# A change to a kernel

A Trainium2 kernel in raw Bass. Each change is traced through the code before it is run; then its result is given, and at the end why.

## The inputs

From the reference program:

~~~python
kernel_name = 'mk_macaron_d2_jaxref_r8_ab7d76'
~~~

The reference program's inputs, by name, type and shape:

~~~text
L0_attn_x: float32 [4, 1024, 256]
L0_attn_Wq: float32 [256, 256]
L0_attn_bq: float32 [256]
L0_attn_Wk: float32 [256, 256]
L0_attn_bk: float32 [256]
L0_attn_Wv: float32 [256, 256]
L0_attn_bv: float32 [256]
L0_attn_Wo: float32 [256, 256]
L0_attn_bo: float32 [256]
L0_ffn_w_router: float32 [256, 16]
L0_ffn_we1: float32 [16, 256, 128]
L0_ffn_we3: float32 [16, 256, 128]
L0_ffn_we2: float32 [16, 128, 256]
L0_ffn_ws1: float32 [256, 512]
L0_ffn_ws3: float32 [256, 512]
L0_ffn_ws2: float32 [512, 256]
L1_attn_Wq: float32 [256, 256]
L1_attn_Wk: float32 [256, 256]
L1_attn_Wv: float32 [256, 256]
L1_attn_Wp: float32 [256, 256]
L1_ffn_lut: float32 [16]
L1_ffn_gate_idx: int32 [688, 256]
L1_ffn_up_idx: int32 [688, 256]
L1_ffn_down_idx: int32 [256, 688]
~~~

## The kernel

This version passes the check below. Parts that the changes do not touch are left out, as marked.

~~~python
import concourse.bass as bass
from concourse import mybir
from contextlib import ExitStack
import itertools
ALU = mybir.AluOpType
ACT = mybir.ActivationFunctionType
AX = mybir.AxisListType
F32 = mybir.dt.float32
F32R = mybir.dt.float32r
BF16 = mybir.dt.bfloat16
I32 = mybir.dt.int32
P = 128
TOK = 4096
D = 256
KD = D // P
TILE = 512
SUB = TILE // P
TILES = TOK // TILE
# ... lines 19 to 21 left out
def wait_alone(engine, sem, value, passed):
    engine.wait_ge(sem, value)
    engine.sem_inc(passed, 1)
HEADS = 16
HD = D // HEADS
SEQ = 1024
BATCH = TOK // SEQ
QT = SEQ // P
VW = 32
BIG = -1e30
QUAD = P // VW
QUADS = HEADS // QUAD
SPLIT = 3
# ... lines 35 to 66 left out
def project_phase(nc, name, x_in, w_qkv, b_qkv, q_dram, k_dram, v_sb, consts, combine=None, lookup=None):
# ... lines 68 to 71 left out
    NQ = 4 * TILES
    with ExitStack() as ctx:
        def sb(n, shape, dt=F32):
            return ctx.enter_context(nc.sbuf_tensor(f"{name}_{n}", shape, dt))
# ... lines 76 to 78 left out
        def sem(n):
            sems.append(ctx.enter_context(nc.semaphore(f"{name}_{n}")))
            return sems[-1]
        w_raw = sb("w_raw", [P, 3, KD, D])
        w_hi = sb("w_hi", [P, 3, KD, D], F32R)
        w_lo = sb("w_lo", [P, 3, KD, D], F32R)
# ... lines 85 to 96 left out
        if biased:
            b_col = sb("b_col", [P, 4])
# ... lines 99 to 108 left out
        b_loaded = sem("b_loaded")
        w_hi_ready = sem("w_hi_ready")
# ... lines 111 to 169 left out
        v_v = v_sb[:, :].rearrange("p (b h k w) -> p b h k w", b=BATCH, h=HEADS, k=QT)
        def x_complete(engine, t):
            engine.wait_ge(x_loaded[t % RX], 16 * (t // RX + 1))
            if combine:
# ... lines 174 to 179 stand in the diff
                def load_x(t):
                    if t >= RX:
                        if combine:
                            sp.wait_ge(x_stored[t % RX], 16 * (t // RX))
                        sp.wait_ge(xn_ready, t - RX + 1)
                    sp.dma_start(x_sb[:, t % RX, :, :], x_in_v[t, :, :, :]).then_inc(x_loaded[t % RX], 16)
# ... lines 186 to 205 left out
                load_x(0)
                for n, w in enumerate(w_qkv):
                    sp.dma_start(w_raw[:, n, :, :], w.rearrange("(k p) o -> p k o", p=P)).then_inc(w_loaded, 16)
                if lookup:
                    sp.dma_start(lut_row[:, :], lut.rearrange("(a n) -> a n", a=1).to_broadcast([P, LUT])).then_inc(lut_loaded, 16)
                    load_idx(0)
                for t in range(1, RX):
# ... lines 213 to 220 stand in the diff
                    for c in range(1, CHUNKS - 1):
                        load_idx(c)
                for t in range(TILES):
# ... lines 224 to 228 left out
                    for m in range(4):
                        dram = (q_dram, k_dram)[m // 2]
                        rows = slice((m % 2) * P, (m % 2 + 1) * P)
                        sp.wait_ge(parts_ready, t * 4 + m + 1)
                        sp.dma_start(dram[t // 2, :, rows, (t % 2) * TILE:(t % 2 + 1) * TILE].rearrange("l r t -> r l t"),
# ... lines 234 to 247 left out
            def _(pool):
                def rstd_of(n):
# ... lines 250 to 258 left out
                    pool.tensor_tensor(shift[:, b, :], minus[:, :], rstd[:, b, :], ALU.mult).then_inc(shift_ready, 1)
# ... lines 260 to 272 left out
                pool.memset(pads[:, :, HD:VW], 0.0).then_inc(ones_ready, 1)
                pool.wait_ge(ones_ready, 1)
                pool.memset(pads[:, :, HD], 1.0).then_inc(ones_ready, 1)
                pool.wait_ge(ones_ready, 2)
            @block.tensor
            def _(pe):
# ... lines 279 to 290 left out
                def project(t, m):
                    if t:
                        pe.wait_ge(rest_ready, (t - 1) * 4 + m + 1)
                    n, cols = m // 2, slice((m % 2) * P, (m % 2 + 1) * P)
                    pairs = []
# ... lines 296 to 298 left out
                    chain(qk_ps[:, m, :], pairs).then_inc(qk_full, 1)
                def values(t, half):
                    if t:
                        pe.wait_ge(v_ready, (t - 1) * 2 + half + 1)
                    for s in range(2):
                        toks = slice((2 * half + s) * P, (2 * half + s + 1) * P)
                        pairs = []
# ... lines 306 to 353 left out
            def _(act):
# ... lines 355 to 363 left out
                def second(t, m):
                    act.wait_ge(rest_ready, 4 * t + m + 1)
                    act.activation(parts[:, t % 2, m, 1, :], rest[:, m % 2, :], ACT.Copy).then_inc(second_ready, 1)
# ... lines 367 to 372 left out
                def normalise(n):
                    act.wait_ge(shift_ready, n + 1)
                    if n >= 2:
                        act.wait_ge(t_full, KD * (n - 2) + KD)
                    for s in range(SUB):
                        last = act.activation(xn[:, n % 2, s, :], x_sb[:, n % RX, s, :], ACT.Identity, bias=shift[:, n % 2, s:s + 1],
                                              scale=rstd[:, n % 2, s:s + 1])
                    last.then_inc(xn_ready, 1)
                def x_hi(n, kd):
                    act.wait_ge(t_full, KD * n + kd + 1)
                    act.activation(xT_hi[:, n % 2, kd, :], t_ps[:, (KD * n + kd) % TB, :], ACT.Copy).then_inc(xh_ready, 1)
                def read_idx(c):
                    act.wait_ge(idx_loaded[idx_slot(c)], 48 if c == CHUNKS - 1 else 48 * (c + 1))
                    act.activation(idx_b[:, c * 3 * D:(c + 1) * 3 * D], idx_int[:, idx_slot(c), :], ACT.Copy).then_inc(idx_ready, 1)
                def copy_found(piece):
                    act.wait_ge(mask_used, (piece + 1) * LUT)
                    if piece >= 2:
                        act.wait_ge(found_stored[piece % 2], 16 * (piece // 2))
# ... lines 391 to 399 stand in the diff
                        read_idx(c)
                    copy_found(0)
                normalise(0)
# ... lines 403 to 406 left out
                if not combine:
                    normalise(1)
# ... lines 409 to 434 left out
            def _(dve):
# ... lines 436 to 438 left out
                def find_moments(n):
# ... lines 440 to 450 left out
                    dve.tensor_scalar(minus[:, :], moments[:, :, 0], -1.0, None, ALU.mult).then_inc(minus_ready, 1)
                def x_lo(n, kd):
                    dve.wait_ge(xh_ready, KD * n + kd + 1)
                    dve.tensor_tensor(xT_lo[:, n % 2, kd, :], t_ps[:, (KD * n + kd) % TB, :], xT_hi[:, n % 2, kd, :].bitcast(F32),
                                      ALU.subtract).then_inc(t_free, 1)
                def take_first(t, m):
# ... lines 457 to 460 left out
                    if biased:
                        dve.scalar_tensor_tensor(out=rest[:, m % 2, :], in0=qk_ps[:, m, :], scalar=b_col[:, m:m + 1], in1=one,
                                                 op0=ALU.add, op1=ALU.subtract).then_inc(rest_ready, 1)
                    else:
                        dve.tensor_tensor(rest[:, m % 2, :], qk_ps[:, m, :], one, ALU.subtract).then_inc(rest_ready, 1)
# ... lines 466 to 481 left out
                if lookup:
# ... lines 483 to 485 left out
                    for l in range(1, SPLIT):
                        dve.wait_ge(lut_step, 2 * l - 1)
                        dve.tensor_tensor(lut_rest[:, l - 1, :], lut_rest[:, l - 2, :] if l > 1 else lut_row[:, :], lut_part[:, l - 1, :],
                                          ALU.subtract).then_inc(lut_step, 1)
                        dve.wait_ge(lut_step, 2 * l)
                        dve.tensor_copy(lut_part[:, l, :], lut_rest[:, l - 1, :]).then_inc(lut_step, 1)
                    dve.wait_ge(lut_step, 2 * SPLIT - 1)
                    for k in range(0, LUT, 4):
                        wide = [P, 4, SPLIT, P]
                        dve.tensor_tensor(diag[:, k:k + 4, :, :], identb[:, :].unsqueeze(1).unsqueeze(1).to_broadcast(wide),
                                          lut_part[:, :, k:k + 4].rearrange("p l k -> p k l").unsqueeze(3).to_broadcast(wide),
# ... lines 497 to 503 stand in the diff
                        for quarter in range(4):
                            masks(half, quarter)
# ... lines 506 to 508 left out
                if biased:
                    dve.memset(ones[:, :].bitcast(F32), 1.0)
                    dve.wait_ge(bv_hi_ready, 1)
                    dve.tensor_tensor(bv_parts[:, 1, :], bv_row[:, :], bv_parts[:, 0, :].bitcast(F32), ALU.subtract)\
# ... lines 513 to 568 left out
def score_banks(quads, banks):
    last = [0] * banks
    units, turns = [], []
    at = use = 0
    def place(width):
        nonlocal at, use
        if at + width > banks:
            at = 0
# ... lines 577 to 579 left out
        at = (at + width) % banks
# ... lines 581 to 589 left out
INVERT_AFTER = (15, 19)
ROUND_AFTER = {3: 0, 15: 1, 40: 2}
PROJECT_AFTER = {17: 0, 23: 1, 29: 2, 35: 3, 41: 4}
def heads_phase(nc, name, q_dram, k_dram, v_sb, o_dram, inv_dram, x_in, x_out, w_o, b_o, consts):
    identb = consts["identb"]
    R = 3
    NQ = BATCH * QUADS
    UNITS = QUAD * QT
    PIECES = QUAD * len(STEPS)
    S = len(STEPS)
    NB = 3
# ... lines 601 to 607 stand in the diff
    scale = float(HD) ** -0.5
# ... lines 609 to 616 stand in the diff
        return TURN_AT[m][1] + 1
    def quad_over(n):
        return unit_over(UNITS * (n + 1) - 1)
    def masks_until(G):
        n, s = divmod(G, S)
        return n * len(DIAGONAL) + sum(d <= s for d in DIAGONAL)
    with ExitStack() as ctx:
        def sb(n, shape, dt=F32):
            return ctx.enter_context(nc.sbuf_tensor(f"{name}_{n}", shape, dt))
# ... lines 626 to 628 left out
        def sem(n):
            sems.append(ctx.enter_context(nc.semaphore(f"{name}_{n}")))
            return sems[-1]
        q_st = sb("q_st", [P, R, QUAD, SEQ], BF16)
        k_st = sb("k_st", [P, R, QUAD, SEQ], BF16)
        row_max = sb("row_max", [P, 2, UNITS])
        max_rest = sb("max_rest", [P, 2, UNITS])
        max_parts = sb("max_parts", [P, 2, SPLIT * UNITS], BF16)
        turned = sb("turned", [P, 2, P], BF16)
        causal = sb("causal", [P, SEQ], BF16)
        masked_s = sb("masked_s", [P, 4, SEQ], BF16)
        probs = sb("probs", [P, NR, QUAD, TILE])
        oT = sb("oT", [P, 2, TILE])
        w_raw = sb("w_raw", [P, KD, D])
        w_hi = sb("w_hi", [P, KD, D], F32R)
# ... lines 644 to 651 stand in the diff
        s_ps = ps("s_ps", [P, SB, TILE])
        st_ps = ps("st_ps", [P, NB, TILE])
        o_ps = ps("o_ps", [P, OB, TILE])
        stack_loaded = [sem(f"stack_loaded{r}") for r in range(R)]
        neg_loaded = [sem(f"neg_loaded{r}") for r in range(2)]
        o_stored = [sem(f"o_stored{r}") for r in range(2)]
# ... lines 658 to 667 left out
        pv_done = sem("pv_done")
        o_free = sem("o_free")
        w_loaded = sem("w_loaded")
# ... lines 671 to 681 stand in the diff
        lo_ready = sem("lo_ready")
        x_loaded = [sem(f"x_loaded{t}") for t in range(TILES)]
        xb_ready = sem("xb_ready")
# ... lines 685 to 690 left out
        def rows_of(t):
            batches = BATCH - 1
            b, half = divmod(t, HALVES)
            at = (b % batches * HEADS * QT * VW) + (HALVES * (b // batches) + half) * KD * TILE
            return v_sb[:, at:at + KD * TILE].rearrange("p (k t) -> p k t", k=KD)
        def x_of(t):
            if t < RX or t == TILES - 1:
                return x_sb[:, t % (TILES - 1), :, :]
# ... lines 699 to 722 stand in the diff
                    sp.dma_start(o_dram[b, quad, :, half * TILE:(half + 1) * TILE], oT[:, half, :]).then_inc(o_stored[half], 16)
                def put_max(m):
# ... lines 725 to 752 stand in the diff
                    sp.dma_start(x_of(t), x_in_v[t, :, :, :]).then_inc(x_loaded[t], 16)
                def store_x(t):
                    sp.wait_ge(y_free, 2 * t + 2)
                    sp.dma_start(x_out_v[t, :, :, :], x_of(t)).then_inc(x_stored if t else x0_stored, 16)
                def output_ahead(n):
                    b, quad = divmod(n, QUADS)
# ... lines 759 to 774 stand in the diff
                if biased:
                    sp.dma_start(b_row[:, :], b_o.rearrange("(a d) -> a d", a=1).to_broadcast([P, D])).then_inc(b_loaded, 16)
                load(2)
                put_max(0)
                for n in range(NQ):
                    if 1 <= n < NQ - 2:
# ... lines 781 to 785 left out
                    if n + 1 < NQ:
                        put_max(n + 1)
                    if n == 0:
# ... lines 789 to 807 stand in the diff
                def split_max(m):
                    p = m % 2
                    part = [max_parts[:, p, l * UNITS:(l + 1) * UNITS] for l in range(SPLIT)]
# ... lines 811 to 815 left out
                    pool.tensor_tensor(max_rest[:, p, :], row_max[:, p, :], part[0], ALU.subtract).then_inc(part_step, 1)
# ... lines 817 to 819 left out
                    pool.tensor_tensor(part[2], max_rest[:, p, :], part[1], ALU.subtract).then_inc(parts_ready, 1)
                def mask(n, s):
                    G = n * S + s
                    pool.wait_ge(exp_done, QUAD * (G + 1))
                    d = probs[:, G % NR, :, 0:P]
                    pool.affine_select(out=d, in_=d, compare_op=ALU.is_ge, fill=0.0, base=0, pattern=[[0, QUAD], [1, P]],
# ... lines 826 to 828 left out
                pool.affine_select(out=causal[:, SEQ - P:], in_=causal[:, SEQ - P:], compare_op=ALU.is_ge, fill=BIG, base=0,
                                   pattern=[[-1, P]], channel_multiplier=1).then_inc(causal_ready, 1)
                pool.wait_ge(causal_ready, 1)
# ... lines 832 to 840 stand in the diff
                    if t == 0:
                        pool.wait_ge(b_loaded, 16)
                    pool.wait_ge(x_loaded[t], 16)
                    xs = x_of(t)
                    pool.tensor_tensor(xs, xs, b_row[:, :].unsqueeze(1).to_broadcast([P, SUB, D]), ALU.add).then_inc(xb_ready, 1)
                split_max(0)
                for n in range(NQ):
                    b, quad = divmod(n, QUADS)
                    for s in DIAGONAL:
                        if s == SUB * 2 and n + 1 < NQ:
                            split_max(n + 1)
                        mask(n, s)
                        if b > 0 and quad >= QUADS - HALVES and s < KD:
# ... lines 854 to 859 left out
            def _(pe):
                def unit(g):
# ... lines 862 to 864 left out
                    if k == 0:
                        pe.wait_ge(stack_loaded[r], LOAD * (n // R + 1))
# ... lines 867 to 875 left out
                def turn_max(m):
                    at, _, over = TURN_AT[m]
# ... lines 878 to 881 left out
                def scores_t(n, s, h):
# ... lines 883 to 887 left out
                    pe.matmul(st_ps[:, v % NB, 0:w], k_st[0:ROWS, n % R, h, j * P:(j + 1) * P],
                              q_st[0:ROWS, n % R, h, first:first + w], start=True, stop=True).then_inc(st_full, 1)
                def times_v(G):
# ... lines 891 to 898 left out
                    else:
                        pe.wait_ge(exp_done, QUAD * (G + 1))
                    for h in range(QUAD):
                        at = ((n * QUAD + h) * QT + j) * VW
                        last = pe.matmul(o_ps[h * VW:(h + 1) * VW, use % OB, TILE - w:TILE], v_sb[:, at:at + VW],
                                         probs[:, G % NR, h, 0:w], start=(j == 0), stop=(s in (SUB - 1, S - 1)))
                    last.then_inc(pv_done, 1)
                def project(u):
                    t, half = divmod(u, 2)
# ... lines 908 to 924 stand in the diff
                pe.wait_ge(ones_ready, 1)
                for n in range(NQ):
                    pe.wait_ge(neg_loaded[n % 2], 16 * (n // 2 + 1))
                    due = 0
                    for s in range(S):
                        for h in range(QUAD):
                            scores_t(n, s, h)
                            p = s * QUAD + h
                            while due < PACE[p]:
                                g = (n + 1) * UNITS + LEAD + due
                                if g < NQ * UNITS:
                                    unit(g)
                                elif g == NQ * UNITS + TURN_AFTER:
# ... lines 938 to 941 left out
                            if n == NQ - 1 and p in PROJECT_AFTER:
                                project(PROJECT_AFTER[p])
                for G in range((NQ - 1) * S + max(VALUES_AFTER.values()) + 1, NQ * S):
# ... lines 945 to 948 left out
            def _(act):
                def copy_out(n, half):
                    act.wait_ge(pv_done, n * S + (SUB if half == 0 else S))
# ... lines 952 to 962 stand in the diff
                    for s, (half, j) in enumerate(STEPS):
                        G = n * S + s
# ... lines 965 to 967 left out
                        for h in range(QUAD):
                            v = G * QUAD + h
# ... lines 970 to 972 left out
                            if s * QUAD + h == COPY_AFTER[0] and n > 0:
                                copy_out(n - 1, 1)
# ... lines 975 to 985 stand in the diff
                    at = TURN_AT[m][0]
                    dve.wait_ge(s_full, turn_over(m))
# ... lines 988 to 1007 stand in the diff
                        dve.wait_ge(xb_ready, t + 1)
                    else:
                        dve.wait_ge(x_loaded[t], 16)
                    for half in range(2):
                        u = 2 * t + half
                        dve.wait_ge(y_full, u + 1)
                        xs = x_of(t)[:, 2 * half:2 * half + 2, :]
                        dve.tensor_tensor(xs, xs, s_ps[:, u % SB, :].rearrange("p (s d) -> p s d", s=2), ALU.add).then_inc(y_free, 1)
                s_banks = s_ps[:, :, :].rearrange("p b t -> p (b t)")
                dve.wait_ge(causal_ready, 1)
                for g in range(NQ * UNITS):
                    n, k = divmod(g, UNITS)
                    h, i = k // QT, QUERY_ORDER[k % QT]
                    (at, use, _), w = UNIT_AT[g], (i + 1) * P
# ... lines 1022 to 1024 left out
                    dve.tensor_tensor_reduce(out=masked_s[:, use % 4, 0:w], in0=s_banks[:, at * TILE:at * TILE + w], in1=causal[:, SEQ - w:SEQ],
# ... lines 1026 to 1028 left out
                        copy_turn(n - 1)
                    b, quad = divmod(n, QUADS)
                    if n == 2 and k == 0:
# ... lines 1032 to 1050 stand in the diff
            def _(sp):
                for s in sems:
                    sp.sem_clear(s)
def make_constants(nc, ctx):
    def sb(n, shape, dt=F32):
        return ctx.enter_context(nc.sbuf_tensor(n, shape, dt))
# ... lines 1057 to 1075 left out
def route_phase(nc, name, x_in, x_mid, xs_dram, slot_dram, w_router, experts, shared, w_hi, w_lo, rows_at, cw_at, tiles, consts, soft):
# ... lines 1077 to 1079 left out
    NC = ws1.shape[1] // P
    HB = 2
    RX = 4
    RAW = 3
# ... lines 1084 to 1089 left out
    with ExitStack() as ctx:
        def sb(n, shape, dt=F32):
            return ctx.enter_context(nc.sbuf_tensor(f"{name}_{n}", shape, dt))
# ... lines 1093 to 1095 left out
        def sem(n):
            sems.append(ctx.enter_context(nc.semaphore(f"{name}_{n}")))
            return sems[-1]
        s_hi = sb("s_hi", [P, NC, 3 * D], F32R)
        s_lo = sb("s_lo", [P, NC, 3 * D], F32R)
        w_raw = sb("w_raw", [P, RAW, 3 * D])
# ... lines 1102 to 1142 left out
        count = sb("count", [P, E])
# ... lines 1144 to 1164 left out
        w_hi_ready = sem("w_hi_ready")
# ... lines 1166 to 1207 left out
        def weight_parts(c, raw):
            gate_up = raw[:, 0:2 * D].rearrange("p (k m h) -> p m k h", k=KD, m=2)
            if c < NC:
                cols = slice(c * P, (c + 1) * P)
# ... lines 1212 to 1221 left out
        with nc.Block() as block:
            @block.sync
            def _(sp):
                def load_x(n):
                    if n >= RX:
                        sp.wait_ge(x_stored[n % RX], 16 * (n // RX))
                    sp.dma_start(x_sb[:, n % RX, :, :], x_in_v[n, :, :, :]).then_inc(x_loaded[n % RX], 16)
# ... lines 1229 to 1256 left out
                for k in range(2):
                    sp.dma_start(slot_dram[k, :].rearrange("(c p) -> p c", p=P), slot_tab[:, k, :],
                                 allow_slow_non_contiguous=True).then_inc(slots_stored, 16)
# ... lines 1260 to 1309 left out
            def _(pe):
# ... lines 1311 to 1322 left out
                def logits(n):
# ... lines 1324 to 1326 left out
                    for s in range(SUB):
                        toks = slice(s * P, (s + 1) * P)
                        pairs = [(part[:, n % 2, kd, toks], wr[:, kd, :, :].rearrange("p l e -> p (l e)"))
# ... lines 1330 to 1332 left out
                def ranks(n):
                    pe.wait_ge(chosen_ready, n + 1)
                    for s in range(SUB):
                        pairs = [(earlier[:, :], chosen[:, n % 2, s, :]), (ones[:, :], carry[:, n % 2, :])]
# ... lines 1337 to 1339 left out
                def gate_up(g):
# ... lines 1341 to 1347 left out
                    for m, (out, full) in enumerate(((g_ps, g_full), (u_ps, u_full))):
                        pairs = []
                        for kd in range(KD):
                            cols = slice((2 * kd + m) * P, (2 * kd + m + 1) * P)
                            pairs += [(s_hi[:, c, cols], xT_hi[:, t % 2, kd, :]), (s_hi[:, c, cols], xT_lo[:, t % 2, kd, :]),
                                      (s_lo[:, c, cols], xT_hi[:, t % 2, kd, :])]
                        chain(out[:, g % 2, :], pairs, True, True).then_inc(full, 1)
                def down(g):
# ... lines 1356 to 1360 left out
                    for m in range(KD):
                        cols = slice(2 * D + m * P, 2 * D + (m + 1) * P)
# ... lines 1363 to 1401 left out
            def _(act):
                def split_hi(c):
                    act.wait_ge(raw_loaded[c % RAW], raw_full(c))
                    act.activation(split_of(c)[0], w_raw[:, c % RAW, :], ACT.Copy).then_inc(w_hi_ready, 1)
                def x_hi(n, kd):
                    act.wait_ge(t_full, TURN["x", n, kd] + 1)
                    act.activation(xT_hi[:, n % 2, kd, :], t_ps[:, :], ACT.Copy).then_inc(xh_ready, 1)
# ... lines 1409 to 1445 left out
            def _(dve):
# ... lines 1447 to 1457 left out
                def normalise(n):
                    dve.wait_ge(rstd_ready, n + 1)
                    if n >= RX:
                        dve.wait_ge(scattered[n % RX], SCATTERED * (n // RX))
                    for s in range(SUB):
                        last = dve.tensor_scalar(xn[:, n % RX, s, :], x_sb[:, n % RX, s, :], moments[:, s, 0:1], rstd[:, s:s + 1],
                                                 ALU.subtract, ALU.mult)
                    last.then_inc(xn_ready, 1)
# ... lines 1466 to 1504 left out
                def locate(n):
                    b = n % 2
                    rows = slice(n * SUB, (n + 1) * SUB)
# ... lines 1508 to 1650 left out
def expert_phase(nc, name, xs_dram, ys_dram, slot_dram, w_hi, w_lo, rows_at, tiles, consts, soft):
# ... lines 1652 to 1655 left out
    RH = 3
    PE_ENGINE, SP_ENGINE = mybir.EngineType.PE, mybir.EngineType.SP
    with ExitStack() as ctx:
        def sb(n, shape, dt=F32):
            return ctx.enter_context(nc.sbuf_tensor(f"{name}_{n}", shape, dt))
# ... lines 1661 to 1663 left out
        def sem(n):
            sems.append(ctx.enter_context(nc.semaphore(f"{name}_{n}")))
            return sems[-1]
# ... lines 1667 to 1697 left out
        with nc.Block() as block:
            @block.sync
            def _(sp):
                for s in range(SLOTS):
                    if s % BATCHED == 0:
                        _, rows = nc.values_load_multi_w_load_instructions(
# ... lines 1704 to 1709 left out
            def _(pool):
# ... lines 1711 to 1716 left out
                at = rows_at[:, :, :].rearrange("p u k -> p (u k)")
# ... lines 1718 to 1733 left out
            def _(pe):
# ... lines 1735 to 1742 left out
                def gate_up(s):
# ... lines 1744 to 1747 left out
                    pairs = []
# ... lines 1749 to 1843 left out
def moe_phase(nc, name, x_in, x_mid, xs_dram, ys_dram, slot_dram, rows_at, cw_at, w_router, we1, we3, we2, ws1, ws3, ws2, consts, soft):
    with nc.sbuf_tensor(f"{name}_tiles", [P, E], F32) as tiles:
        with nc.sbuf_tensor(f"{name}_w_hi", [P, E, 3 * D], F32R) as w_hi:
            with nc.sbuf_tensor(f"{name}_w_lo", [P, E, 3 * D], F32R) as w_lo:
# ... lines 1848 to 1850 left out
def lut_phase(nc, name, x_in, x_out, w_dram, inter, consts, combine=None):
    ident, eps, neg_half = consts["ident"], consts["eps"], consts["neg_half"]
    NC = -(-inter // P)
# ... lines 1854 to 1857 left out
    RAW = 3
# ... lines 1859 to 1863 left out
        def sb(n, shape, dt=F32):
            return ctx.enter_context(nc.sbuf_tensor(f"{name}_{n}", shape, dt))
# ... lines 1866 to 1868 left out
        def sem(n):
            sems.append(ctx.enter_context(nc.semaphore(f"{name}_{n}")))
            return sems[-1]
        w_hi = sb("w_hi", [P, NC, 3 * D], F32R)
        w_lo = sb("w_lo", [P, NC, 3 * D], F32R)
        w_raw = sb("w_raw", [P, NC, 3 * D])
# ... lines 1875 to 1896 left out
        w_hi_ready = sem("w_hi_ready")
# ... lines 1898 to 1925 left out
        def rows_of(c):
            return slice(0, P) if c < FULL else lower
# ... lines 1928 to 1930 left out
                def load_x(n):
                    if n >= RX:
                        sp.wait_ge(x_stored[n % RX], 16 * (n // RX))
                    sp.dma_start(x_sb[:, n % RX, :, :], x_in_v[n, :, :, :]).then_inc(x_loaded[n % RX], 16)
# ... lines 1935 to 2044 left out
                def normalise(n):
                    act.wait_ge(shift_ready, n + 1)
                    if n >= 2:
                        act.wait_ge(t_full, TURN["x", n - 2, 1] + 1)
                    for s in range(SUB):
                        last = act.activation(xn[:, n % 2, s, :], x_sb[:, n % RX, s, :], ACT.Identity, bias=shift[:, n % 2, s:s + 1],
                                              scale=rstd[:, n % 2, s:s + 1])
                    last.then_inc(xn_ready, 1)
# ... lines 2053 to 2182 left out
def attention_phase(nc, name, x_in, x_out, q_dram, k_dram, o_dram, inv_dram, w_qkv, b_qkv, w_o, b_o, consts, combine=None, lookup=None):
    with nc.sbuf_tensor(f"{name}_v_sb", [P, BATCH * HEADS * QT * VW], F32) as v_sb:
        project_phase(nc, f"{name}_proj", x_in, w_qkv, b_qkv, q_dram, k_dram, v_sb, consts, combine, lookup)
        heads_phase(nc, f"{name}_heads", q_dram, k_dram, v_sb, o_dram, inv_dram, combine[0] if combine else x_in, x_out, w_o, b_o, consts)
def macaron(nc, t, out):
# ... lines 2188 to 2193 left out
    q_dram = dram("q_dram", [BATCH, SPLIT, D, SEQ], BF16)
    k_dram = dram("k_dram", [BATCH, SPLIT, D, SEQ], BF16)
    o_dram = dram("o_dram", [BATCH, QUADS, P, SEQ])
    inv_dram = dram("inv_dram", [TILES, HEADS, TILE])
# ... lines 2198 to 2203 left out
    with ExitStack() as ctx:
# ... lines 2205 to 2208 left out
        rows_at = ctx.enter_context(nc.sbuf_tensor("rows_at", [P, TILES * SUB, TOP_K], I32))
# ... lines 2210 to 2233 left out
        name, _, turned = entry.partition(" ")
# ... lines 2235 to 2246 left out
~~~

## The check

Each version is built for the chip and then run in the instruction-level simulator with its race detector on. The run must end, and the outputs must be finite and agree with the reference within bounds. A version can fail by a data race, a semaphore race, a deadlock, NaN or inf, wrong values, a read of memory that it has not written, or a refusal by the build. The simulator fills memory that was never written with NaN and refuses most reads of bytes that still belong to an earlier tile.

## Change 1, to the kernel above

~~~diff
--- before.py
+++ after.py
@@ -174,6 +174,10 @@
                 engine.wait_ge(y_used, SUB * (t + 1))
         def idx_slot(c):
             return 1 if c == CHUNKS - 1 else 0
+        def in_order(w, n):
+            return w[:, n, :, :].rearrange("p k (m d h) -> p (k m) d h", d=HD, h=HEADS // KD) if n < 2 else w[:, n, :, :]
+        def by_dim(w, n):
+            return w[:, n, :, :].rearrange("p k (m h d) -> p (k m) d h", d=HD, h=HEADS // KD) if n < 2 else w[:, n, :, :]
         with nc.Block() as block:
             @block.sync
             def _(sp):
@@ -213,8 +217,9 @@
                     load_x(t)
                 if biased:
                     for n in range(2):
-                        sp.dma_start(b_col[:, 2 * n:2 * n + 2], b_qkv[n].rearrange("(m p) -> p m", p=P),
-                                     allow_slow_non_contiguous=True).then_inc(b_loaded, 16)
+                        for m in range(KD):
+                            some = b_qkv[n][m * P:(m + 1) * P].rearrange("(h d) -> d h", d=HD)
+                            sp.dma_start(b_col[:, 2 * n + m:2 * n + m + 1], some, allow_slow_non_contiguous=True).then_inc(b_loaded, 16)
                     sp.dma_start(bv_row[:, :], b_qkv[2].rearrange("(a d) -> a d", a=1)).then_inc(b_loaded, 16)
                 if lookup:
                     load_idx(CHUNKS - 1)
@@ -391,9 +396,9 @@
                     act.activation(found[:, piece % 2, :], w_ps[:, :], ACT.Copy).then_inc(found_ready, 1)
                 for n in range(3):
                     act.wait_ge(w_loaded, 48)
-                    act.activation(w_hi[:, n, :, :], w_raw[:, n, :, :], ACT.Copy).then_inc(w_hi_ready, 1)
+                    act.activation(in_order(w_hi, n), by_dim(w_raw, n), ACT.Copy).then_inc(w_hi_ready, 1)
                 if biased:
-                    act.wait_ge(b_loaded, 48)
+                    act.wait_ge(b_loaded, 80)
                     act.activation(bv_parts[:, 0, :], bv_row[:, :], ACT.Copy).then_inc(bv_hi_ready, 1)
                 if lookup:
                     for c in range(CHUNKS):
@@ -497,7 +502,7 @@
                                           ALU.mult).then_inc(diag_ready, 1)
                 for n in range(3):
                     dve.wait_ge(w_hi_ready, n + 1)
-                    dve.tensor_tensor(w_lo[:, n, :, :], w_raw[:, n, :, :], w_hi[:, n, :, :].bitcast(F32), ALU.subtract)\
+                    dve.tensor_tensor(in_order(w_lo, n), by_dim(w_raw, n), in_order(w_hi, n).bitcast(F32), ALU.subtract)\
                         .then_inc(w_ready, 1)
                 for half in range(2):
                     if lookup:
@@ -601,7 +606,7 @@
     NR = 4
     DEPTH = 6 * HD
     ROWS = DEPTH + SPLIT
-    LOAD = 12 * 16
+    LOAD = 2 * SPLIT * 16
     SB, OB = 4, 1
     UNIT_AT, TURN_AT = score_banks(NQ, SB)
     DIAGONAL = [s for s, (half, j) in enumerate(STEPS) if j * P >= half * TILE]
@@ -609,8 +614,9 @@
     biased = b_o is not None
     RB, RX, RS = 2, 3, 4
     HALVES = SEQ // TILE
-    SUMS = P // HEADS
+    SUMS = P * KD // HEADS
     EARLY = TILES - HALVES
+    LATE = [(EARLY, 0), (EARLY + 1, 0), (EARLY, 1), (EARLY + 1, 1)]
     def unit_over(g):
         return UNIT_AT[g][1] + 1
     def turn_over(m):
@@ -644,8 +650,8 @@
         w_lo = sb("w_lo", [P, KD, D], F32R)
         b_row = sb("b_row", [P, D])
         x_sb = sb("x_sb", [P, RX, SUB, D])
-        sums = sb("sums", [P, RS, TILE // SUMS])
-        inv = sb("inv", [P, RS, TILE // SUMS])
+        sums = sb("sums", [P, RS, KD, TILE // SUMS])
+        inv = sb("inv", [P, RS, KD, TILE // SUMS])
         inv_all = sb("inv_all", [P, RB, KD, TILE])
         rows_hi = sb("rows_hi", [P, 2, KD, TILE], F32R)
         rows_lo = sb("rows_lo", [P, 2, KD, TILE], F32R)
@@ -671,11 +677,11 @@
         b_loaded = sem("b_loaded")
         w_hi_ready = sem("w_hi_ready")
         w_ready = sem("w_ready")
-        rows_loaded = [sem(f"rows_loaded{r}") for r in range(2)]
-        sums_loaded = [sem(f"sums_loaded{r}") for r in range(2)]
+        rows_loaded = [[sem(f"rows_loaded{r}_{kd}") for kd in range(KD)] for r in range(2)]
+        sums_loaded = [[sem(f"sums_loaded{r}_{kd}") for kd in range(KD)] for r in range(2)]
         inv_ready = sem("inv_ready")
-        inv_stored = [sem(f"inv_stored{r}") for r in range(2)]
-        inv_loaded = [sem(f"inv_loaded{r}") for r in range(RB)]
+        inv_stored = [[sem(f"inv_stored{r}_{kd}") for kd in range(KD)] for r in range(2)]
+        inv_loaded = [[sem(f"inv_loaded{r}_{kd}") for kd in range(KD)] for r in range(RB)]
         early_ready = sem("early_ready")
         late_ready = sem("late_ready")
         hi_ready = sem("hi_ready")
@@ -699,24 +705,37 @@
             b, half = divmod(t - RX, HALVES)
             at = (b + 1) * HEADS * QT * VW + (HALVES + half) * KD * TILE
             return v_sb[:, at:at + SUB * D].rearrange("p (s d) -> p s d", s=SUB)
-        def rows_complete(engine, t):
+        def rows_complete(engine, t, kd):
             if t < EARLY:
-                engine.wait_ge(early_ready, KD * t + KD)
+                engine.wait_ge(early_ready, KD * t + kd + 1)
             else:
-                engine.wait_ge(late_ready, KD * (t - EARLY) + KD)
+                engine.wait_ge(late_ready, LATE.index((t, kd)) + 1)
+        def inverted(t, kd):
+            return KD * t + kd + 1 if t < EARLY else KD * EARLY + LATE.index((t, kd)) + 1
+        def put_inverses(engine, t, kd):
+            engine.wait_ge(inv_ready, inverted(t, kd))
+            some = inv_dram[t, kd * HEADS // KD:(kd + 1) * HEADS // KD, :]
+            engine.dma_start(some.rearrange("h (a c) -> (h a) c", a=SUMS), inv[:, t % RS, kd, :]).then_inc(inv_stored[t % 2][kd], 16)
+        def spread_inverses(engine, t, kd):
+            engine.wait_ge(inv_stored[t % 2][kd], 16 * (t // 2 + 1))
+            if t >= RB:
+                rows_complete(engine, t - RB, KD - 1)
+            some = inv_dram[t, kd * HEADS // KD:(kd + 1) * HEADS // KD, :]
+            engine.dma_start(inv_all[:, t % RB, kd, :], some.unsqueeze(1).to_broadcast([HEADS // KD, HD, TILE]))\
+                  .then_inc(inv_loaded[t % RB][kd], 16)
         with nc.Block() as block:
             @block.sync
             def _(sp):
                 def load(n):
                     b, quad = divmod(n, QUADS)
                     r = n % R
-                    rows = slice(quad * QUAD * HD, (quad + 1) * QUAD * HD)
-                    q_v = [q_dram[b, l, rows, :].rearrange("(h d) t -> d h t", d=HD) for l in range(SPLIT)]
-                    k_v = [k_dram[b, l, rows, :].rearrange("(h d) t -> d h t", d=HD) for l in range(SPLIT)]
-                    for at, (ql, kl) in enumerate(((0, 0), (1, 0), (2, 0), (0, 1), (1, 1), (0, 2))):
-                        to = slice(at * HD, (at + 1) * HD)
-                        sp.dma_start(q_st[to, r, :, :], q_v[ql]).then_inc(stack_loaded[r], 16)
-                        sp.dma_start(k_st[to, r, :, :], k_v[kl]).then_inc(stack_loaded[r], 16)
+                    rows = slice(quad // 2 * P, (quad // 2 + 1) * P)
+                    q_v, k_v = (x[b, :, rows, :].rearrange("l (d q h) t -> l d q (h t)", d=HD, h=QUAD)[:, :, quad % 2, :] for x in (q_dram, k_dram))
+                    for l in range(SPLIT):
+                        at, count = sum(SPLIT - m for m in range(l)), SPLIT - l
+                        to = slice(at * HD, (at + count) * HD)
+                        sp.dma_start(q_st[to, r, :, :], q_v[0:count]).then_inc(stack_loaded[r], 16)
+                        sp.dma_start(k_st[to, r, :, :], k_v[l:l + 1].to_broadcast([count, HD, QUAD * SEQ])).then_inc(stack_loaded[r], 16)
                 def store(n, half):
                     b, quad = divmod(n, QUADS)
                     sp.wait_ge(o_free, 2 * n + half + 1)
@@ -725,28 +744,15 @@
                     sp.wait_ge(s_free, turn_over(m))
                     sp.dma_start(q_st[DEPTH:ROWS, m % R, :, :].rearrange("l h t -> l (h t)"),
                                  turned[0:SPLIT * UNITS, m % 2, :]).then_inc(neg_loaded[m % 2], 16)
-                def load_rows(t):
+                def load_rows(t, kd):
                     b, half = divmod(t, HALVES)
-                    sp.wait_ge(o_stored[half], 16 * QUADS * (b + 1))
+                    sp.wait_ge(o_stored[half], 16 * (QUADS * b + QUADS // KD * (kd + 1)))
                     cols = slice(half * TILE, (half + 1) * TILE)
-                    heads = o_dram[b, :, :, cols].rearrange("c (h w) t -> (c h) w t", w=VW)
                     if t >= RS:
-                        sp.wait_ge(inv_ready, t - RS + 1)
-                    sp.dma_start(sums[:, t % RS, :], heads[:, HD, :].rearrange("h (a c) -> h a c", a=SUMS)).then_inc(sums_loaded[t % 2], 16)
-                    for kd in range(KD):
-                        some = o_dram[b, 2 * kd:2 * kd + 2, :, cols].rearrange("c (h w) t -> (c h) w t", w=VW)
-                        sp.dma_start(rows_of(t)[:, kd, :], some[:, 0:HD, :]).then_inc(rows_loaded[t % 2], 16)
-                def store_inv(t):
-                    sp.wait_ge(inv_ready, t + 1)
-                    sp.dma_start(inv_dram[t, :, :].rearrange("h (a c) -> (h a) c", a=SUMS), inv[:, t % RS, :]).then_inc(inv_stored[t % 2], 16)
-                def load_inv(t):
-                    sp.wait_ge(inv_stored[t % 2], 16 * (t // 2 + 1))
-                    if t >= RB:
-                        rows_complete(sp, t - RB)
-                    for kd in range(KD):
-                        some = inv_dram[t, kd * HEADS // KD:(kd + 1) * HEADS // KD, :]
-                        sp.dma_start(inv_all[:, t % RB, kd, :], some.unsqueeze(1).to_broadcast([HEADS // KD, HD, TILE]))\
-                            .then_inc(inv_loaded[t % RB], 16)
+                        sp.wait_ge(inv_ready, inverted(t - RS, kd))
+                    some = o_dram[b, 2 * kd:2 * kd + 2, :, cols].rearrange("c (h w) t -> (c h) w t", w=VW)
+                    sp.dma_start(sums[:, t % RS, kd, :], some[:, HD, :].rearrange("h (a c) -> h a c", a=SUMS)).then_inc(sums_loaded[t % 2][kd], 16)
+                    sp.dma_start(rows_of(t)[:, kd, :], some[:, 0:HD, :]).then_inc(rows_loaded[t % 2][kd], 16)
                 def load_x(t):
                     if t == TILES - 1:
                         sp.wait_ge(x0_stored, 16)
@@ -759,16 +765,22 @@
                     t = (b - 1) * HALVES
                     if b > 0:
                         if quad == 0:
-                            load_rows(t)
-                            load_rows(t + 1)
+                            for kd in range(KD):
+                                load_rows(t, kd)
+                                load_rows(t + 1, kd)
                             if b > 1:
                                 load_x(RX + t - HALVES)
                                 load_x(RX + t - HALVES + 1)
                         elif quad == 1:
-                            store_inv(t)
-                            store_inv(t + 1)
-                            load_inv(t)
-                            load_inv(t + 1)
+                            for u in (t, t + 1):
+                                for kd in range(KD):
+                                    put_inverses(sp, u, kd)
+                            for u in (t, t + 1):
+                                for kd in range(KD):
+                                    spread_inverses(sp, u, kd)
+                    if n == NQ - 2:
+                        load_rows(EARLY, 0)
+                        load_rows(EARLY + 1, 0)
                 load(0)
                 load(1)
                 sp.dma_start(w_raw[:, :, :], w_o.rearrange("(k p) o -> p k o", p=P)).then_inc(w_loaded, 16)
@@ -789,19 +801,18 @@
                         for t in range(RX):
                             load_x(t)
                     output_ahead(n)
-                load_rows(EARLY)
+                    if n == NQ - 1:
+                        for t in (EARLY, EARLY + 1):
+                            put_inverses(sp, t, 0)
+                        for t in (EARLY, EARLY + 1):
+                            spread_inverses(sp, t, 0)
+                load_rows(EARLY, 1)
                 store_x(0)
-                store_inv(EARLY)
-                load_inv(EARLY)
+                load_x(TILES - 1)
                 store(NQ - 1, 1)
-                load_rows(EARLY + 1)
+                load_rows(EARLY + 1, 1)
                 for t in range(1, TILES):
                     store_x(t)
-                    if t == 1:
-                        load_x(TILES - 1)
-                    elif t == 2:
-                        store_inv(EARLY + 1)
-                        load_inv(EARLY + 1)
                 sp.wait_ge(x_stored, 16 * (TILES - 1))
             @block.gpsimd
             def _(pool):
@@ -832,9 +843,8 @@
                 pool.memset(k_st[DEPTH:ROWS, :, :, :], -1.0).then_inc(ones_ready, 1)
                 pool.wait_ge(ones_ready, 1)
                 def normalise(t, kd):
-                    if kd == 0:
-                        pool.wait_ge(rows_loaded[t % 2], 16 * KD * (t // 2 + 1))
-                        pool.wait_ge(inv_loaded[t % RB], 16 * KD * (t // RB + 1))
+                    pool.wait_ge(rows_loaded[t % 2][kd], 16 * (t // 2 + 1))
+                    pool.wait_ge(inv_loaded[t % RB][kd], 16 * (t // RB + 1))
                     rows = rows_of(t)[:, kd, :]
                     pool.tensor_tensor(rows, rows, inv_all[:, t % RB, kd, :], ALU.mult).then_inc(early_ready, 1)
                 def add_bias(t):
@@ -908,17 +918,19 @@
                     if u == 0:
                         pe.wait_ge(w_ready, 1)
                         pe.wait_ge(s_free, turn_over(NQ - 1))
-                    pe.wait_ge(lo_ready, t + 1)
+                    pe.wait_ge(lo_ready, KD * t + (1 if t == TILES - 1 else KD))
                     if u >= SB:
                         pe.wait_ge(y_free, u - SB + 1)
-                    for s in range(2):
-                        toks = slice((2 * half + s) * P, (2 * half + s + 1) * P)
-                        pairs = []
-                        for kd in range(KD):
-                            pairs += [(rows_hi[:, t % 2, kd, toks], w_hi[:, kd, :]), (rows_hi[:, t % 2, kd, toks], w_lo[:, kd, :]),
-                                      (rows_lo[:, t % 2, kd, toks], w_hi[:, kd, :])]
-                        for n, (a, b) in enumerate(pairs):
-                            last = pe.matmul(s_ps[:, u % SB, s * D:(s + 1) * D], a, b, start=(n == 0), stop=(n == len(pairs) - 1))
+                    for kd in range(KD):
+                        if t == TILES - 1 and kd == 1:
+                            pe.wait_ge(lo_ready, KD * TILES)
+                        for s in range(2):
+                            toks = slice((2 * half + s) * P, (2 * half + s + 1) * P)
+                            pairs = [(rows_hi[:, t % 2, kd, toks], w_hi[:, kd, :]), (rows_hi[:, t % 2, kd, toks], w_lo[:, kd, :]),
+                                     (rows_lo[:, t % 2, kd, toks], w_hi[:, kd, :])]
+                            for n, (a, b) in enumerate(pairs):
+                                last = pe.matmul(s_ps[:, u % SB, s * D:(s + 1) * D], a, b, start=(kd == 0 and n == 0),
+                                                 stop=(kd == KD - 1 and n == len(pairs) - 1))
                     last.then_inc(y_full, 1)
                 for g in range(UNITS + LEAD):
                     unit(g)
@@ -952,11 +964,11 @@
                     if n > 0:
                         act.wait_ge(o_stored[half], 16 * n)
                     act.activation(oT[:, half, :], o_ps[:, (2 * n + half) % OB, :], ACT.Copy).then_inc(o_free, 1)
-                def round_rows(t):
+                def round_rows(t, kd):
                     if t >= 2:
                         act.wait_ge(y_full, 2 * t - 2)
-                    rows_complete(act, t)
-                    act.activation(rows_hi[:, t % 2, :, :], rows_of(t), ACT.Copy).then_inc(hi_ready, 1)
+                    rows_complete(act, t, kd)
+                    act.activation(rows_hi[:, t % 2, kd, :], rows_of(t)[:, kd, :], ACT.Copy).then_inc(hi_ready, 1)
                 act.wait_ge(w_loaded, 16)
                 act.activation(w_hi[:, :, :], w_raw[:, :, :], ACT.Copy).then_inc(w_hi_ready, 1)
                 for n in range(NQ):
@@ -975,11 +987,19 @@
                             if s * QUAD + h == COPY_AFTER[1]:
                                 copy_out(n, 0)
                             if n == NQ - 1 and s * QUAD + h in ROUND_AFTER:
-                                round_rows(ROUND_AFTER[s * QUAD + h])
-                round_rows(len(ROUND_AFTER))
+                                for kd in range(KD):
+                                    round_rows(ROUND_AFTER[s * QUAD + h], kd)
                 copy_out(NQ - 1, 1)
-                for t in range(len(ROUND_AFTER) + 1, TILES):
-                    round_rows(t)
+                for t in range(len(ROUND_AFTER), TILES - 1):
+                    if t == EARLY - 2:
+                        put_inverses(act, EARLY, 1)
+                        spread_inverses(act, EARLY, 1)
+                    for kd in range(KD):
+                        round_rows(t, kd)
+                round_rows(TILES - 1, 0)
+                put_inverses(act, TILES - 1, 1)
+                spread_inverses(act, TILES - 1, 1)
+                round_rows(TILES - 1, 1)
             @block.vector
             def _(dve):
                 def copy_turn(m):
@@ -988,20 +1008,19 @@
                     if m >= 2:
                         dve.wait_ge(neg_loaded[m % 2], 16 * (m // 2))
                     dve.tensor_copy(turned[0:SPLIT * UNITS, m % 2, :], s_ps[0:SPLIT * UNITS, at, 0:P]).then_inc(s_free, 1)
-                def invert(t):
-                    dve.wait_ge(sums_loaded[t % 2], 16 * (t // 2 + 1))
+                def invert(t, kd):
+                    dve.wait_ge(sums_loaded[t % 2][kd], 16 * (t // 2 + 1))
                     if t >= RS:
-                        dve.wait_ge(inv_stored[t % 2], 16 * ((t - RS) // 2 + 1))
-                    dve.reciprocal(inv[:, t % RS, :], sums[:, t % RS, :]).then_inc(inv_ready, 1)
-                def normalise(t):
-                    dve.wait_ge(rows_loaded[t % 2], 16 * KD * (t // 2 + 1))
-                    dve.wait_ge(inv_loaded[t % RB], 16 * KD * (t // RB + 1))
-                    for kd in range(KD):
-                        rows = rows_of(t)[:, kd, :]
-                        dve.tensor_tensor(rows, rows, inv_all[:, t % RB, kd, :], ALU.mult).then_inc(late_ready, 1)
-                def split(t):
-                    dve.wait_ge(hi_ready, t + 1)
-                    dve.tensor_tensor(rows_lo[:, t % 2, :, :], rows_of(t), rows_hi[:, t % 2, :, :].bitcast(F32),
+                        dve.wait_ge(inv_stored[t % 2][kd], 16 * ((t - RS) // 2 + 1))
+                    dve.reciprocal(inv[:, t % RS, kd, :], sums[:, t % RS, kd, :]).then_inc(inv_ready, 1)
+                def normalise(t, kd):
+                    dve.wait_ge(rows_loaded[t % 2][kd], 16 * (t // 2 + 1))
+                    dve.wait_ge(inv_loaded[t % RB][kd], 16 * (t // RB + 1))
+                    rows = rows_of(t)[:, kd, :]
+                    dve.tensor_tensor(rows, rows, inv_all[:, t % RB, kd, :], ALU.mult).then_inc(late_ready, 1)
+                def split(t, kd):
+                    dve.wait_ge(hi_ready, KD * t + kd + 1)
+                    dve.tensor_tensor(rows_lo[:, t % 2, kd, :], rows_of(t)[:, kd, :], rows_hi[:, t % 2, kd, :].bitcast(F32),
                                       ALU.subtract).then_inc(lo_ready, 1)
                 def add_output(t):
                     if biased:
@@ -1032,19 +1051,30 @@
                         dve.wait_ge(w_hi_ready, 1)
                         dve.tensor_tensor(w_lo[:, :, :], w_raw[:, :, :], w_hi[:, :, :].bitcast(F32), ALU.subtract).then_inc(w_ready, 1)
                     if b > 0 and quad == 2 and k in INVERT_AFTER:
-                        invert((b - 1) * HALVES + INVERT_AFTER.index(k))
+                        for kd in range(KD):
+                            invert((b - 1) * HALVES + INVERT_AFTER.index(k), kd)
                 copy_turn(NQ - 1)
+                invert(EARLY, 0)
+                invert(EARLY + 1, 0)
                 for t in range(TILES):
-                    split(t)
-                    if t > 0:
+                    if t == TILES - 1:
+                        split(t, 0)
                         add_output(t - 1)
+                        normalise(t, 1)
+                        split(t, 1)
+                    else:
+                        for kd in range(KD):
+                            split(t, kd)
+                        if t > 0:
+                            add_output(t - 1)
                     if t == 1:
-                        invert(EARLY)
-                    elif t == 3:
-                        normalise(EARLY)
-                        invert(EARLY + 1)
-                    elif t == 5:
-                        normalise(EARLY + 1)
+                        invert(EARLY, 1)
+                    elif t == 2:
+                        normalise(EARLY, 0)
+                        normalise(EARLY + 1, 0)
+                    elif t == 4:
+                        normalise(EARLY, 1)
+                        invert(EARLY + 1, 1)
                 add_output(TILES - 1)
         with nc.Block() as block:
             @block.sync
~~~

### Trace

1. Hunks in order.
   - `in_order`/`by_dim`: views of the projection weights.
   - `b_col` load: four DMAs instead of two. ACT's wait on `b_loaded` goes 48 to 80.
   - `w_hi`/`w_lo` are written through the new views.
   - `LOAD` 192 to 96; `SUMS` 8 to 16; new `LATE`; `sums`/`inv` get a KD axis.
   - `rows_loaded`, `sums_loaded`, `inv_stored`, `inv_loaded` get one semaphore per kd.
   - `rows_complete`, `inverted`, `put_inverses`, `spread_inverses` are new or changed; `load` uses 6 DMAs; `load_rows` is per kd.
   - Tiles 6 and 7 (`EARLY` = 6) have half 0 loaded at n = 14. ACT issues some inverse DMAs.
   - Pool `normalise`, ACT `round_rows` and DVE `invert`/`normalise`/`split` go per kd.
   - PE `project` puts kd outside s in a bank of `s_ps`.

2. Weight views. KD = 2, HD = 16, h = 8, so m = 2. `in_order` is [128, 4, 16, 8] in memory order; `by_dim` has steps 128, 1, 16. The axes k and m merge because 256 = 2·128. Three free dims on a DVE `tensor_tensor` already occur in the `diag[:, k:k + 4, :, :]` line. New row p of half m is d·8 + h. The bias view `"(h d) -> d h"` yields the same order over 128 partitions. Four plus one DMAs give 80, matching the wait. Lines 457 to 460, ahead of DVE's `if biased:`, are left out; nothing printed contradicts the new count.

3. Do the heads read that order? `"l (d q h) t -> l d q (h t)"` reads row d·8 + q·4 + h, with q = quad % 2 and half quad // 2, which is head 4·quad + h. The stacks are l = 0: at 0, count 3; l = 1: at 3, count 2; l = 2: at 5, count 1. The q parts are 0,1,2,0,1,0 and the k parts 0,0,0,1,1,2, exactly the old list. Six DMAs give 96 = `LOAD`. The differing source and destination shapes carry equal counts (48·4096 for l = 0), as `put_max` also has.

4. Sums: `[8, 512]` becomes `[8, 16, 32]` into 128 partitions of 32, and `put_inverses` writes the same layout back. `sums` keeps 4·64 floats per partition. Space is unchanged.

5. Order counts. DVE inverts early tiles as (t,0),(t,1), giving 12, then (6,0),(7,0),(6,1),(7,1). `inverted` gives 13, 14, 15, 16, which is the same order. The late normalises run (6,0),(7,0) at t = 2, (6,1) at t = 4, (7,1) at t = 7, matching `LATE.index`.

6. Does the tail deadlock? SP at n = 15 waits `inv_ready` 13, supplied by `invert(EARLY, 0)` after `copy_turn(NQ - 1)`, whose sums were loaded at n = 14. `load_rows(EARLY, 1)` waits `o_stored[0]` 256, which needs the store of (15, 0); that store sits in the left-out lines 781 to 785, and the old code waited for 256 at the same point. DVE's `invert(EARLY, 1)` at t = 1 follows `add_output(0)`, then ACT's put at t = 4 gets 15. `round_rows(7, 0)` needs `late_ready` 2 and `y_full` 12. DVE `split(7, 0)` then `add_output(6)` needs `y_full` 14, which PE gives for t = 6 before tile 7. `normalise(7, 1)` waits on ACT's spread, issued after `round_rows(7, 0)`. PE for u = 14 waits `lo_ready` 15, then 16. No cycle appears.

7. Are the parity semaphores still separated in time? `load_rows(EARLY + 1, 0)` at n = 14 raises `rows_loaded[1][0]` from 48 toward 64. Tile 5's wait for 48 is Pool's. The `early_ready` order and the guard `quad >= QUADS - HALVES and s < KD` place it at n = 15, though the call itself is in left-out lines. SP's waits before that load are `o_stored[1]` 224 and `inv_ready` for tile 3. Neither is a wait for tile 5's `rows_loaded` count, and the Trainium skill's DMA page says completion is not FIFO per issuing engine. So tile 7's increments could help meet tile 5's wait. This is a possible semaphore race, resting partly on unprinted lines. For `inv_loaded`, by contrast, `rows_complete(engine, t - RB, KD - 1)` holds back the later spread.

8. `project`. `s_ps[:, u % SB, :]` is 512 fp32 = 2048 bytes, one bank; s = 0 uses columns 0:256 and s = 1 uses 256:512, on all 128 partitions. The new issue order for one u is:
   - kd 0, s 0: `start=(kd == 0 and n == 0)` is true, then two adds into columns 0:256.
   - kd 0, s 1: start is true again, in the same bank and the same four quadrants.
   - kd 1, s 0: start is false for all three matmuls.
   - kd 1, s 1: start is false.

   Is the second start harmless to columns 0:256? The Trainium skill's PSUM page says a `first_mm` matmul clears the written bits of the whole 2 KiB bank on the quadrants it writes, not just its own columns, while the data stays. So when kd 1, s 0 arrives with start false, the bits of 0:256 are clear. Its first matmul overwrites the kd 0 sum and sets the bits; its other two add. The s = 1 half has no later start and ends complete.

   The old loop finished both kd inside each s before the next start, so the s = 0 sum was already complete when its bits were cleared. The new nesting leaves two groups open in one bank.

9. Effect. Subtiles 0 and 2 of every tile (`2 * half + s` with s = 0) lose the contribution of the first 128 attention channels to the output projection. `add_output` reads them from `s_ps[:, u % SB, :]` and adds them to x. The values are finite because every byte was written. This occurs for all 16 u on every schedule, since PE completes matmuls in order. The wait on `lo_ready` between the kd halves does not alter the bits. Half of all tokens are affected, far beyond rounding.

10. Ranking. The bank-wide clear in `project` is certain and independent of timing. The `rows_loaded[1][0]` overlap is a real exposure but depends on completion order and on left-out Pool lines. The layout changes, counts and tail waits trace clean. The forecast is that the run ends with finite outputs that disagree with the reference; a semaphore-race report is the second possibility.

Verdict before the run: it gives wrong values (chance of passing: 4 in 100).

### Result

The version failed with a semaphore race.

~~~text
SemaphoreRace: Pool (I-17953) waits for semaphore $167 attn0_heads_rows_loaded1_0 >= 48, which can be met by SP (I-17412) (incremented it to 48) and also by SP (I-17469) (incremented it to 64): on hardware the wait may pass after either.
~~~

## Trying a fix

Step 7 found it: Pool's wait for 48 is tile 5's, and SP's increment to 64 is tile 7's at n = 14. The repair must order each rows load after its predecessor's completion, in `load_rows`, for both parities. Step 8's `project` fault, still hidden, is mended too.

~~~diff
--- before.py
+++ after.py
@@ -753,4 +753,6 @@
                     some = o_dram[b, 2 * kd:2 * kd + 2, :, cols].rearrange("c (h w) t -> (c h) w t", w=VW)
                     sp.dma_start(sums[:, t % RS, kd, :], some[:, HD, :].rearrange("h (a c) -> h a c", a=SUMS)).then_inc(sums_loaded[t % 2][kd], 16)
+                    if t >= 2:
+                        sp.wait_ge(rows_loaded[t % 2][kd], 16 * (t // 2))
                     sp.dma_start(rows_of(t)[:, kd, :], some[:, 0:HD, :]).then_inc(rows_loaded[t % 2][kd], 16)
                 def load_x(t):
@@ -922,9 +924,9 @@
                     if u >= SB:
                         pe.wait_ge(y_free, u - SB + 1)
-                    for kd in range(KD):
-                        if t == TILES - 1 and kd == 1:
-                            pe.wait_ge(lo_ready, KD * TILES)
-                        for s in range(2):
-                            toks = slice((2 * half + s) * P, (2 * half + s + 1) * P)
+                    for s in range(2):
+                        toks = slice((2 * half + s) * P, (2 * half + s + 1) * P)
+                        for kd in range(KD):
+                            if t == TILES - 1 and s == 0 and kd == 1:
+                                pe.wait_ge(lo_ready, KD * TILES)
                             pairs = [(rows_hi[:, t % 2, kd, toks], w_hi[:, kd, :]), (rows_hi[:, t % 2, kd, toks], w_lo[:, kd, :]),
                                      (rows_lo[:, t % 2, kd, toks], w_hi[:, kd, :])]
~~~

SP now issues the increment to 64 only after the counted increments reached 48, so Pool's wait cannot be met by it early. The new waits depend only on DMAs already issued and close no cycle. Each `project` subtile again completes both kd before the next start clears the bank's bits; tile 7 still begins at `lo_ready` 15. The remaining risk is another early semaphore or a count in left-out lines, such as `b_loaded`. Chance of passing: 84 in 100.

The patched version passed the check.

The pass confirms that the reported race is gone and that no second fault shows. Neither hunk was tested alone, so the `project` fault is not proven by the run, and the patched version was not run on a chip. The patch cures the fault. For the reported pair the try's "must" is too strict: an issue of tile 7's load ordered after Pool's wait for tile 5 would also have met the rule. SP now stands still until the earlier rows have landed, for every t >= 2, and for tile 7 the kd 0 products of s = 1 come after the wait for `lo_ready` 16.

## Why change 1 failed

The rule is that an increment which a `wait_ge` did not count is safe when it is ordered after that wait, or after the increments that the wait counted; here tile 7's was not shown to be either. Before the change tile 7's rows were loaded after `store(NQ - 1, 1)`, likely ordered through the last masks, which stand behind Pool's work on tile 5; that link is not printed.

Whether a chip could be harmed is not shown: the Trainium skill's DMA page says that two DMAs in flight on one semaphore let the later one's engine increments fill the earlier count, but also that each engine's increment lands after that engine's earlier writes, and before tile 7's load SP had waited in `spread_inverses` for `inv_stored` 48, raised by DMAs that it issued after tile 5's rows.

For `project`, the PSUM page's rule decides: a start clears the bits of the whole bank on the quadrants it writes, so a sum in that bank and those quadrants has to be complete before the next start there, or the later sum, in other columns, has to go without a start of its own. The old nesting, with s outside kd, kept that order.

The trace in hindsight. Step 7 found this pair but called it "a possible semaphore race", and step 10 said it "depends on completion order", ranking the wrong sum first. That was the error. The detector judges order, not timing: the report does not need tile 7's DMA to land first, and it stops the run before outputs are compared. The printed load under `if n == NQ - 2` and its two waits pointed to this, though SP's lines 781 to 785 and Pool's call are left out. Step 7 also left `sums_loaded` unchecked; SP's `put_inverses(sp, u, kd)` for tile 5 waits `inv_ready` 12, so that one was ordered.

Step 8's second fault stands by the PSUM page, but its effect was never seen in a run.

To carry over. When a load is moved earlier, check for each semaphore it raises that the issue is ordered after the previous user's wait on that slot, or after the increments which that wait counts; an unordered one is reported during the run, before outputs are compared.
